# A change to a kernel

A Trainium2 kernel in Tile. Each change is traced through the code before it is run; then its result is given, and at the end why.

## The inputs

From the reference program:

~~~python
kernel_name = 'mk_macaron_d1_jaxref_r4_0ed17a'
~~~

The reference program's inputs, by name, type and shape:

~~~text
L0_attn_x: float32 [4, 1024, 512]
L0_attn_W_in: float32 [2048, 512]
L0_attn_conv_w: float32 [1024, 4]
L0_attn_conv_b: float32 [1024]
L0_attn_Wx: float32 [160, 1024]
L0_attn_dt_ln_w: float32 [128]
L0_attn_b_ln_w: float32 [16]
L0_attn_c_ln_w: float32 [16]
L0_attn_Wdt: float32 [1024, 128]
L0_attn_dt_bias: float32 [1024]
L0_attn_A: float32 [1024, 16]
L0_attn_D: float32 [1024]
L0_attn_Wout: float32 [512, 1024]
L0_ffn_gate_w: float32 [1408, 512]
L0_ffn_up_w: float32 [1408, 512]
L0_ffn_down_w: float32 [512, 1408]
L0_ffn_gate_s: float32 [1408]
L0_ffn_up_s: float32 [1408]
L0_ffn_down_s: float32 [512]
~~~

## The kernel

This version passes the check below.

~~~python
from contextlib import ExitStack
import concourse.bass as bass
import concourse.tile as tile
from concourse import mybir
from concourse.masks import make_identity
from concourse._compat import with_exitstack
F32 = mybir.dt.float32
AF = mybir.ActivationFunctionType
ALU = mybir.AluOpType
PSUM = bass.MemoryType.PSUM
P = 128
B, L, H = 4, 1024, 512
I, N, K, R = 1024, 16, 4, 128
INTER = 1408
EPS = 1e-5
KH = H // P
NI = I // P
NF = INTER // P
T = 256
J = T // P
CPB = L // T
NCS = B * CPB
Q = 32
S = P // Q
NS = N // S
BC = 2 * N
RO = R + BC
HEAD = 10
LEAD = 13
RING = 15
@with_exitstack
def macaron_kernel(ctx: ExitStack, tc: tile.TileContext, a: dict, out: bass.AP):
    nc = tc.nc
    const = ctx.enter_context(tc.tile_pool(name="const", bufs=1))
    small = ctx.enter_context(tc.tile_pool(name="small", bufs=4))
    p1 = ctx.enter_context(tc.tile_pool(name="p1", bufs=1))
    p2 = ctx.enter_context(tc.tile_pool(name="p2", bufs=2))
    p3 = ctx.enter_context(tc.tile_pool(name="p3", bufs=3))
    p4 = ctx.enter_context(tc.tile_pool(name="p4", bufs=4))
    p8 = ctx.enter_context(tc.tile_pool(name="p8", bufs=8))
    ring = ctx.enter_context(tc.tile_pool(name="ring", bufs=RING))
    dram = ctx.enter_context(tc.tile_pool(name="scratch", bufs=1, space=bass.MemoryType.DRAM))
    dram4 = ctx.enter_context(tc.tile_pool(name="scratch4", bufs=4, space=bass.MemoryType.DRAM))
    ps_a = ctx.enter_context(tc.tile_pool(name="ps_a", bufs=4, space=PSUM))
    ps_y = ctx.enter_context(tc.tile_pool(name="ps_y", bufs=1, space=PSUM))
    ps_m = ctx.enter_context(tc.tile_pool(name="ps_m", bufs=3, space=PSUM))
    yps = ps_y.tile([P, 2, T], F32, name="yps")
    ident = const.tile([P, P], F32, name="ident")
    make_identity(nc, ident)
    neg_half = const.tile([P, 4], F32, name="neg_half")
    nc.gpsimd.memset(neg_half, -0.5)
    fold = const.tile([P, Q], F32, name="fold")
    nc.vector.tensor_tensor(fold, ident[:, 0:Q], ident[:, Q : 2 * Q], ALU.add)
    for s in range(2, S):
        nc.vector.tensor_tensor(fold, fold, ident[:, s * Q : (s + 1) * Q], ALU.add)
    gate_s = const.tile([P, NF], F32, name="gate_s")
    up_s = const.tile([P, NF], F32, name="up_s")
    conv_w = const.tile([P, NI, K], F32, name="conv_w")
    conv_b = const.tile([P, NI], F32, name="conv_b")
    dt_b = const.tile([P, NI], F32, name="dt_b")
    d_w = const.tile([P, NI], F32, name="d_w")
    a_w = const.tile([P, NI * S, NS], F32, name="a_w")
    ln_w = const.tile([P, RO], F32, name="ln_w")
    ds2 = const.tile([P, H], F32, name="ds2")
    w_x = const.tile([P, NI, RO], F32, name="w_x")
    w_dt = const.tile([P, I], F32, name="w_dt")
    state = const.tile([P, NI * S, NS], F32, name="state")
    g_all = const.tile([P, NI, T], F32, name="g")
    back = const.tile([P, KH, K - 1], F32, name="back")
    def load_small():
        nc.scalar.dma_start(out=gate_s, in_=a["gate_s"])
        nc.scalar.dma_start(out=up_s, in_=a["up_s"])
        for t, n in ((conv_w, "conv_w"), (conv_b, "conv_b"), (dt_b, "dt_bias"), (d_w, "D"), (a_w, "A")):
            nc.scalar.dma_start(out=t, in_=a[n])
        for o, n, m in ((0, "dt_ln_w", R), (R, "b_ln_w", N), (R + N, "c_ln_w", N)):
            nc.scalar.dma_start(out=ln_w[:, o : o + m], in_=a[n].partition_broadcast(P))
        nc.scalar.dma_start(out=ds2, in_=a["down_s"].partition_broadcast(P))
        nc.vector.tensor_scalar(ds2, ds2, 0.5, None, ALU.mult)
    def load(**kw):
        return tc.keep_in_program_order(nc.sync.dma_start(**kw))
    def load_resident():
        load(out=w_x, in_=a["Wx"].rearrange("(k p) o -> p k o", p=P))
        load(out=w_dt, in_=a["Wdt"])
    class Work:
        def __init__(self, cost, vector, emit, blocks=(), until=None, settled=False):
            self.cost, self.vector, self.emit, self.settled = cost, vector, emit, settled
            self.blocks, self.until = blocks, until or self
    queue = []
    given, held = {}, {}
    def fetch():
        while queue and sum(map(len, held.values())) < LEAD:
            w = queue[0]
            got = given.setdefault(id(w), [])
            name, it = w.blocks[len(got)]
            t = ring.tile([P, H], F32, tag="w", name=f"w_{name}")
            load(out=t, in_=a[name][it])
            got.append(t)
            held.setdefault(id(w.until), []).append(t)
            if len(got) == len(w.blocks):
                queue.pop(0)
    stores = []
    def store(out, in_):
        stores.append([0, out, in_])
    def write(age=0):
        while stores and stores[0][0] >= age:
            _, out, in_ = stores.pop(0)
            load(out=out, in_=in_)
    pin = tc.keep_in_program_order
    deferred = []
    def defer(parts, emit):
        deferred.append([parts, emit])
    def passed(entries):
        for e in entries:
            e[0] -= 1
        while deferred and deferred[0][0] <= 0:
            deferred.pop(0)[1]()
    def settle():
        while deferred:
            deferred.pop(0)[1]()
    def do(w):
        if w.settled:
            settle()
        before = list(deferred) if w.cost else []
        if w.blocks:
            got = given.pop(id(w))
            assert len(got) == len(w.blocks)
            w.emit(got)
        else:
            w.emit()
        passed(before)
        held.pop(id(w), None)
        fetch()
        for x in stores:
            x[0] += 1
        write(2)
    NOTHING = Work(0, 0, lambda: None)
    def then(f, *args):
        return Work(0, 0, lambda: f(*args))
    def cols(t):
        return t.rearrange("p (k o) -> p k o", k=KH)
    x1 = [dram.tile([P, H], F32, name=f"x1_{r}") for r in range(B * L // P)]
    x2 = [dram.tile([P, H], F32, name=f"x2_{r}") for r in range(B * L // P)]
    def stats(src, name):
        stt = small.tile([P, nc.vector.BN_STATS_DIM], F32, tag="st", name=f"st{name}")
        mv = small.tile([P, nc.vector.BN_AGGR_DIM], F32, tag="mv", name=f"mv{name}")
        ve = small.tile([P, 1], F32, tag="ve", name=f"ve{name}")
        rs = small.tile([P, 1], F32, tag="rs", name=f"rs{name}")
        nb = small.tile([P, 1], F32, tag="nb", name=f"nb{name}")
        nc.vector.bn_stats(stt, src)
        nc.vector.bn_aggr(mv, stt)
        nc.gpsimd.tensor_scalar(ve, mv[:, 1:2], EPS, None, ALU.add)
        nc.gpsimd.tensor_tensor(rs, ve, neg_half[:, 0:1], ALU.pow)
        nc.gpsimd.tensor_scalar(nb, mv[:, 0:1], rs, -1.0, ALU.mult, ALU.mult)
        xn = p3.tile([P, H], F32, tag="xn", name=f"xn{name}")
        cell = [xn, lambda: pin(nc.scalar.activation(xn, src, AF.Identity, bias=nb, scale=rs))]
        defer(1, lambda: cell[1] and (cell[1](), cell.__setitem__(1, None)))
        return cell
    def flip(cell, dst, name, more=lambda: None):
        xn, norm = cell
        if norm:
            norm()
            cell[1] = None
        tp = ps_m.tile([P, KH, P], F32, tag="mm", name=f"tp{name}")
        for k in range(KH):
            nc.tensor.transpose(tp[:, k, :], xn[:, k * P : (k + 1) * P], ident)
        def out_of():
            pin(nc.scalar.copy(dst, tp))
            more()
        defer(1, out_of)
    class FFN:
        def __init__(self, name, halves):
            self.name, self.halves = name, halves
            self.n = len(halves) * T
            self.x = {}
        def load(self, h):
            if self.halves[h][0] == 2:
                settle()
                write()
            stage, c = self.halves[h]
            for j in range(J):
                r = c * J + j
                t = self.x[h, j] = p8.tile([P, H], F32, tag="xf", name=f"xf{self.name}_{h}_{j}")
                load(out=t, in_=a["x"][r * P : (r + 1) * P, :] if stage == 1 else x2[r])
        def stats(self, h, j):
            return stats(self.x[h, j], f"f{self.name}_{h}_{j}")
        def flip(self, xn, h, j):
            if not hasattr(self, "xT"):
                self.xT = p1.tile([P, KH, 2 * T], F32, tag="fxT", name=f"fxT{self.name}")
            o = h * T + j * P
            flip(xn, self.xT[:, :, o : o + P], f"f{self.name}_{h}_{j}")
        def product(self, name, it, t):
            o = ps_m.tile([P, 2 * T], F32, tag="mm", name=f"{name}{self.name}_{it}")
            w = cols(t)
            for k in range(KH):
                nc.tensor.matmul(
                    o[:, : self.n], lhsT=w[:, k, :], rhs=self.xT[:, k, : self.n],
                    start=(k == 0), stop=(k == KH - 1),
                )
            return o[:, : self.n]
        def gate(self):
            self.done = 0
            def part(it):
                def emit(w):
                    if it == 0:
                        self.hd = p1.tile([P, NF, 2 * T], F32, tag="hd", name=f"hd{self.name}")
                    gp = self.product("gate_w", it, w[0])
                    nc.scalar.activation(
                        self.hd[:, it, : self.n], gp, AF.Copy, scale=gate_s[:, it : it + 1]
                    )
                    if it % 4 == 3 or it == NF - 1:
                        h = self.hd[:, self.done : it + 1, : self.n]
                        nc.scalar.activation(h, h, AF.Silu)
                        self.done = it + 1
                return Work(KH * self.n, 0, emit, [("gate_w", it)], settled=it == 0)
            return [part(it) for it in range(NF)]
        def up(self):
            def part(it):
                def emit(w):
                    up = self.product("up_w", it, w[0])
                    h = self.hd[:, it, : self.n]
                    nc.vector.scalar_tensor_tensor(h, up, up_s[:, it : it + 1], h, ALU.mult, ALU.mult)
                return Work(KH * self.n, self.n, emit, [("up_w", it)])
            return [part(it) for it in range(NF)]
        def down(self):
            parts = [(h, j) for h in range(len(self.halves)) for j in range(J)]
            wd = []
            def part(h, j):
                def emit(w=None):
                    wd.extend(w or [])
                    nm = f"{self.name}_{h}_{j}"
                    op = ps_m.tile([P, H], F32, tag="mm", name=f"fo{nm}")
                    o = h * T + j * P
                    for it in range(NF):
                        nc.tensor.matmul(
                            op, lhsT=self.hd[:, it, o : o + P], rhs=wd[it],
                            start=(it == 0), stop=(it == NF - 1),
                        )
                    x = self.x[h, j]
                    tmp = p2.tile([P, H], F32, tag="tmp", name=f"tmp{nm}")
                    stage, c = self.halves[h]
                    r = c * J + j
                    def scaled():
                        pin(nc.vector.tensor_tensor(tmp, op, ds2, ALU.mult))
                        defer(1, added)
                    def added():
                        pin(nc.gpsimd.tensor_tensor(x, x, tmp, ALU.add))
                        store(x1[r] if stage == 1 else out[r * P : (r + 1) * P, :], x)
                    defer(1, scaled)
                return Work(NF * H, H, emit, [("down_w", it) for it in range(NF)] if h + j == 0 else ())
            r = [part(h, j) for h, j in parts]
            r[0].until, r[0].settled = r[-1], True
            return r
    st = {k: {} for k in range(NCS)}
    def prep_load(k):
        settle()
        write()
        for j in range(J):
            x = st[k]["xi", j] = p4.tile([P, H], F32, tag="xi", name=f"xi{k}_{j}")
            load(out=x, in_=x1[k * J + j])
    def prep_stats(k, j):
        return stats(st[k]["xi", j], f"m{k}_{j}")
    def prep_flip(k, j, xn):
        if j == 0:
            st[k]["xnT"] = p1.tile([P, KH, K - 1 + T], F32, tag="xnT", name=f"mxT{k}")
        xnT = st[k]["xnT"]
        def edges():
            if j == 0 and k % CPB == 0:
                pin(nc.gpsimd.memset(xnT[:, :, 0 : K - 1], 0.0))
            elif j == 0:
                pin(nc.gpsimd.tensor_copy(xnT[:, :, 0 : K - 1], back))
            if j == J - 1:
                pin(nc.gpsimd.tensor_copy(back, xnT[:, :, T : T + K - 1]))
        o = K - 1 + j * P
        flip(xn, xnT[:, :, o : o + P], f"m{k}_{j}", edges)
    def prep_conv(k):
        def part(i):
            def emit(w):
                if i == 0:
                    st[k]["u"] = p2.tile([P, NI, T], F32, tag="u", name=f"u{k}")
                u = st[k]["u"]
                hp = ps_m.tile([P, 512], F32, tag="mm", name=f"hp{k}_{i}")
                w = cols(w[0])
                for kk in range(KH):
                    nc.tensor.matmul(
                        hp[:, : K - 1 + T], lhsT=w[:, kk, :], rhs=st[k]["xnT"][:, kk, :],
                        start=(kk == 0), stop=(kk == KH - 1),
                    )
                nc.scalar.activation(
                    u[:, i, :], hp[:, 0:T], AF.Identity,
                    bias=conv_b[:, i : i + 1], scale=conv_w[:, i, 0:1],
                )
                def taps():
                    for q in range(1, K):
                        pin(nc.vector.scalar_tensor_tensor(
                            u[:, i, :], hp[:, q : q + T], conv_w[:, i, q : q + 1], u[:, i, :],
                            ALU.mult, ALU.add,
                        ))
                    if i == NI - 1:
                        defer(1, lambda: pin(nc.scalar.activation(u, u, AF.Silu)))
                defer(1, taps)
            return Work(KH * T, 4 * T, emit, [("W_in", i)], settled=i == 0)
        return [part(i) for i in range(NI)]
    def prep_params(k):
        d = st[k]
        sn = [None] * J
        parts = ((0, R), (R, N), (R + N, N))
        def product(j):
            def emit():
                if j == 0:
                    d["sp"] = ps_m.tile([P, J, T], F32, tag="mm", name=f"sp{k}")
                sp = d["sp"]
                for i in range(NI):
                    nc.tensor.matmul(
                        sp[:, j, :RO], lhsT=d["u"][:, i, j * P : (j + 1) * P], rhs=w_x[:, i, :],
                        start=(i == 0), stop=(i == NI - 1),
                    )
                if j == J - 1:
                    scaled(sp)
            return Work(NI * RO, H, emit, settled=j == 0)
        def scaled(sp):
            todo = []
            for j in range(J):
                nm = f"{k}_{j}"
                sq = p1.tile([P, RO], F32, tag="sq", name=f"sq{nm}")
                ss = small.tile([P, 3], F32, tag="ss", name=f"ss{nm}")
                rr = small.tile([P, 3], F32, tag="rr", name=f"rr{nm}")
                sn[j] = p2.tile([P, RO], F32, tag="sn", name=f"sn{nm}")
                for q, (o, m) in enumerate(parts):
                    nc.scalar.activation(
                        sq[:, o : o + m], sp[:, j, o : o + m], AF.Square, accum_out=ss[:, q : q + 1]
                    )
                nc.gpsimd.tensor_scalar(ss[:, 0:1], ss[:, 0:1], 1.0 / R, EPS, ALU.mult, ALU.add)
                nc.gpsimd.tensor_scalar(ss[:, 1:3], ss[:, 1:3], 1.0 / N, EPS, ALU.mult, ALU.add)
                nc.gpsimd.tensor_tensor(rr, ss, neg_half[:, 0:3], ALU.pow)
                todo.append((j, rr))
            def weigh():
                for j, rr in todo:
                    for q, (o, m) in enumerate(parts):
                        pin(nc.vector.scalar_tensor_tensor(
                            sn[j][:, o : o + m], sp[:, j, o : o + m], rr[:, q : q + 1],
                            ln_w[:, o : o + m], ALU.mult, ALU.mult,
                        ))
            defer(1, weigh)
        def turn():
            tsT = d["tsT"] = p1.tile([P, T], F32, tag="tsT", name=f"tsT{k}")
            bcT = p1.tile([BC, T], F32, tag="bcT", name=f"bcT{k}")
            t1 = ps_m.tile([P, 2, T], F32, tag="mm", name=f"t1{k}")
            for j in range(J):
                c = slice(j * P, (j + 1) * P)
                nc.tensor.transpose(t1[:, 0, c], sn[j][:, 0:R], ident)
                nc.tensor.transpose(t1[0:BC, 1, c], sn[j][:, R:RO], ident)
            nc.vector.tensor_copy(tsT, t1[:, 0, :])
            nc.vector.tensor_copy(bcT, t1[0:BC, 1, :])
            row = dram4.tile([BC // S, S, T], F32, tag="bcd", name=f"bcd{k}")
            load(out=row.rearrange("g s t -> (g s) t"), in_=bcT)
            bc = d["bc"] = p2.tile([P, BC // S, T], F32, tag="bc", name=f"bc{k}")
            for s in range(S):
                load(
                    out=bc[s * Q : (s + 1) * Q],
                    in_=row[:, s, :].unsqueeze(0).to_broadcast([Q, BC // S, T]),
                )
            d["ready"] = True
        return [product(j) for j in range(J)] + [NOTHING, Work(2 * J * P, H, turn, settled=True)]
    def head(k, i):
        d = st[k]
        nm = f"{k}_{i}"
        dp = ps_m.tile([P, 2, T], F32, tag="mm", name=f"dp{nm}")
        z = p1.tile([P, 2, T], F32, tag="z", name=f"z{nm}")
        e = p1.tile([P, 2, T], F32, tag="e", name=f"e{nm}")
        lg = p1.tile([P, 2, T], F32, tag="lg", name=f"lg{nm}")
        dd = p2.tile([P, 2, 2, T], F32, tag="dd", name=f"dd{nm}")
        de = dd[:, :, 0, :]
        for q in range(2):
            nc.tensor.matmul(
                dp[:, q, :], lhsT=w_dt[:, (i + q) * P : (i + q + 1) * P], rhs=d["tsT"],
                start=True, stop=True,
            )
        for q in range(2):
            nc.scalar.activation(z[:, q, :], dp[:, q, :], AF.Abs, bias=dt_b[:, i + q : i + q + 1])
            nc.scalar.activation(dd[:, q, 0, :], dp[:, q, :], AF.Relu, bias=dt_b[:, i + q : i + q + 1])
        nc.scalar.activation(z, z, AF.Exp, scale=-1.0)
        nc.scalar.activation(lg, z, AF.Ln, bias=1.0)
        def rest():
            pin(nc.gpsimd.tensor_scalar(e, z, 1.0, 1.0, ALU.add, ALU.subtract))
            pin(nc.gpsimd.tensor_tensor(e, e, z, ALU.subtract))
            pin(nc.gpsimd.tensor_tensor(lg, lg, e, ALU.subtract))
            pin(nc.gpsimd.tensor_tensor(de, de, lg, ALU.add))
            pin(nc.gpsimd.tensor_tensor(dd[:, :, 1, :], de, d["u"][:, i : i + 2, :], ALU.mult))
        d["rest", i] = rest
        d["dd", i] = dd[:, 0]
        d["dd", i + 1] = dd[:, 1]
    def rest(k, i):
        st[k]["rest", i]()
    def rows(k, i):
        row = st[k]["row", i] = dram4.tile([S, Q, 2 * T], F32, tag="row", name=f"row{k}_{i}")
        load(out=row.rearrange("j p t -> (j p) t"), in_=st[k]["dd", i].rearrange("p a t -> p (a t)"))
    def spread(k, i):
        rep = st[k]["rep", i] = p2.tile([P, S, 2, T], F32, tag="rep", name=f"rep{k}_{i}")
        for s in range(S):
            load(
                out=rep[s * Q : (s + 1) * Q].rearrange("p j a t -> p j (a t)"),
                in_=st[k]["row", i].rearrange("j p t -> p j t"),
            )
    def gate(k):
        def part(i):
            def emit(w):
                assert k == 0 or ("gated", i) in st[k - 1]
                gp = ps_m.tile([P, 512], F32, tag="mm", name=f"gp{k}_{i}")
                w = cols(w[0])
                for kk in range(KH):
                    nc.tensor.matmul(
                        gp[:, :T], lhsT=w[:, kk, :], rhs=st[k]["xnT"][:, kk, K - 1 :],
                        start=(kk == 0), stop=(kk == KH - 1),
                    )
                nc.scalar.copy(g_all[:, i, :], gp[:, :T])
                if i == NI - 1:
                    nc.scalar.activation(g_all, g_all, AF.Silu)
            return Work(KH * T, 0, emit, [("W_in", NI + i)])
        return [part(i) for i in range(NI)]
    def unit(k, i, g):
        d = st[k]
        rep = d["rep", i]
        first, last = k % CPB == 0, k % CPB == CPB - 1
        nm = f"{k}_{i}_{g}"
        b0 = i * S
        if g == 0:
            d["yp"] = yps[:, i % 2, :]
        yp = d["yp"]
        pr = p3.tile([P, S, T], F32, tag="pr", name=f"pr{nm}")
        for h in range(0, S, 2):
            hs = slice(h, h + 2)
            da = ps_a.tile([P, 2, T], F32, tag="da", name=f"da{nm}_{h}")
            sb = p4.tile([P, 2, T], F32, tag="sb", name=f"sb{nm}_{h}")
            for j in range(2):
                nc.scalar.activation(
                    da[:, j, :], rep[:, h + j, 0, :], AF.Exp, scale=a_w[:, b0 + h + j, g : g + 1]
                )
            nc.gpsimd.tensor_tensor(
                sb, rep[:, hs, 1, :], d["bc"][:, g : g + 1, :].to_broadcast([P, 2, T]), ALU.mult
            )
            for j in range(2):
                nc.vector.tensor_tensor_scan(
                    da[:, j, :], da[:, j, :], sb[:, j, :],
                    0.0 if first else state[:, b0 + h + j, g : g + 1], ALU.mult, ALU.add,
                )
            if not last:
                nc.scalar.copy(state[:, b0 + h : b0 + h + 2, g : g + 1], da[:, :, T - 1 : T])
            nc.vector.tensor_tensor(
                pr[:, hs, :], da, d["bc"][:, NS + g : NS + g + 1, :].to_broadcast([P, 2, T]), ALU.mult
            )
        summed.append((k, i, g, yp, pr))
    summed = []
    def add_up():
        k, i, g, yp, pr = summed.pop(0)
        for j in range(S):
            nc.tensor.matmul(
                yp[j * Q : (j + 1) * Q, :], lhsT=fold, rhs=pr[:, j, :],
                start=(g == 0), stop=(g == NS - 1),
            )
        if g == NS - 1:
            u = st[k]["u"][:, i, :]
            nc.vector.scalar_tensor_tensor(u, u, d_w[:, i : i + 1], yp, ALU.mult, ALU.add)
    def gated(k, i):
        u = st[k]["u"][:, i, :]
        nc.gpsimd.tensor_tensor(u, u, g_all[:, i, :], ALU.mult)
        st[k]["gated", i] = True
    def tail_load(k):
        for j in range(J):
            x = st[k]["xo", j] = p4.tile([P, H], F32, tag="xi", name=f"xo{k}_{j}")
            load(out=x, in_=x1[k * J + j])
    def tail(k):
        wo = []
        def part(j):
            def emit(w=None):
                wo.extend(w or [])
                assert all(("gated", i) in st[k] for i in range(NI))
                x = st[k]["xo", j]
                op = ps_m.tile([P, H], F32, tag="mm", name=f"op{k}_{j}")
                for i in range(NI):
                    nc.tensor.matmul(
                        op, lhsT=st[k]["u"][:, i, j * P : (j + 1) * P], rhs=wo[i],
                        start=(i == 0), stop=(i == NI - 1),
                    )
                nc.vector.tensor_tensor(x, x, op, ALU.add)
                store(x2[k * J + j], x)
            return Work(NI * H, H, emit, [("Wout", i) for i in range(NI)] if j == 0 else (), settled=j == 0)
        r = [part(j) for j in range(J)]
        r[0].until = r[-1]
        return r
    def weave(xs, by):
        r = []
        for n, w in enumerate(xs):
            r.append(w)
            r += by[n : n + 1]
        return r, by[len(xs) :]
    def flips(f, prep, halves=None):
        seq = []
        if f:
            seq = [(h, j) for h in (range(len(f.halves)) if halves is None else halves) for j in range(J)]
        if prep is not None:
            seq += [(None, j) for j in range(J)]
        xn = {}
        def begin(n):
            if n < len(seq):
                h, j = seq[n]
                xn[n] = prep_stats(prep, j) if h is None else f.stats(h, j)
        def start():
            begin(0)
            begin(1)
        def part(n):
            def emit():
                h, j = seq[n]
                if h is None:
                    prep_flip(prep, j, xn[n])
                else:
                    f.flip(xn[n], h, j)
                begin(n + 2)
            return Work(KH * P, H if n + 2 < len(seq) else 0, emit)
        return [Work(0, 2 * H, start)] + [part(n) for n in range(len(seq))]
    beside = {0: [(1, 1), (1, 2)]}
    for k in range(1, NCS):
        beside[k] = ([(1, k + 2)] if k + 2 < NCS else []) + ([(2, k - 2)] if k >= 2 else [])
    beside[NCS - 2].append((2, NCS - 3))
    beside[NCS - 1] = [(2, NCS - 2)]
    ffn = {k: FFN(k, beside[k]) for k in range(NCS)}
    def late(k):
        return k >= NCS - 2
    def before(k):
        f = ffn[k]
        for h in range(len(f.halves)):
            if not (late(k) and h == len(f.halves) - 1):
                f.load(h)
    def background(k):
        f = ffn[k]
        if k == 0:
            down, turn, params = f.down(), flips(None, 1), prep_params(1)
            ready[k] = params[-1]
            return (
                gate_0[7:] + f.up() + down[:J] + [then(prep_load, 1), turn[0]]
                + weave(down[J:], turn[1:])[0] + [then(before, 1)]
                + weave(prep_conv(1), flips(ffn[1], None))[0] + [NOTHING] + params
            )
        prep = k + 1 if k + 1 < NCS else None
        gates, out_of = gate(k), tail(k - 1)
        turn = flips(None, prep) if prep is not None else []
        conv = params = []
        if prep is not None:
            conv, params = prep_conv(prep), prep_params(prep)
            ready[k] = params[-1]
        parts = [then(tail_load, k - 1)]
        if prep is not None:
            parts.append(then(prep_load, k + 1))
        if late(k):
            parts += [out_of[0], out_of[1], then(f.load, len(f.halves) - 1)]
            own = flips(f, None, [len(f.halves) - 1])
            parts += [gates[0], own[0], gates[1], gates[2], own[1], gates[3], own[2]]
            p = turn + gates[4:]
        else:
            parts += turn[:1]
            p = [NOTHING] * 4 + gates + turn[1:] + out_of
        p = p + conv
        p = [p[n : n + 2] for n in range(0, len(p), 2)] + [[NOTHING]] * 4 + [[w] for w in params]
        turn = []
        if k + 1 < NCS:
            turn = flips(ffn[k + 1], None, range(len(ffn[k + 1].halves) - late(k + 1)))
        tiles = f.gate() + f.up()
        for n, w in enumerate(tiles):
            parts.append(w)
            for q in p[n : n + 1]:
                parts += q
            if n == NF and k + 1 < NCS:
                parts.append(then(before, k + 1))
            if n == len(tiles) - 2:
                parts += turn[:1]
        w, turn = weave(turn[1:2] + f.down(), [NOTHING] + turn[2:])
        return parts + w + turn
    ready = {}
    start = FFN("p", [(1, 0)])
    down, gate_0 = start.down(), ffn[0].gate()
    turn_f, turn_m = flips(ffn[0], None), flips(None, 0)
    front = flips(start, None) + start.gate() + [then(load_resident)] + start.up()
    front += [down[0], turn_f[0], down[1], then(prep_load, 0)] + turn_f[1:] + [gate_0[0], gate_0[1]]
    front += [turn_m[0], gate_0[2]] + turn_m[1:] + weave(prep_conv(0), gate(0))[0]
    front += weave(gate_0[3:7], prep_params(0))[0]
    beside_scan = [background(k) for k in range(NCS)]
    end = FFN("e", [(2, NCS - 1)])
    back_end = [then(tail_load, NCS - 1)] + tail(NCS - 1) + [then(end.load, 0)]
    back_end += flips(end, None) + end.gate() + end.up() + end.down()
    for w in front + [w for b in beside_scan for w in b] + back_end:
        if w.blocks:
            queue.append(w)
    start.load(0)
    load_small()
    fetch()
    ffn[0].load(0)
    ffn[0].load(1)
    for w in front:
        do(w)
    head(0, 0)
    rest(0, 0)
    for i in range(2):
        rows(0, i)
        spread(0, i)
    head(0, 2)
    rest(0, 2)
    units = NI * NS
    unit_t, unit_v = 3 * T // 2, S * 3 * T
    for k in range(NCS):
        more = k + 1 < NCS
        parts, n, done, vector = list(beside_scan[k]), 0, 0, 0
        total = sum(w.cost for w in parts) + units * unit_t
        total_v = sum(w.vector for w in parts) + units * unit_v
        upto = parts.index(ready[k]) + 1 if more else 0
        length = len(parts)
        def step():
            w = parts.pop(0)
            do(w)
            return w.cost, w.vector
        def ahead(tiles):
            return k + (i + tiles) // NI, (i + tiles) % NI
        for i in range(NI):
            for g in range(NS):
                unit(k, i, g)
                if i == 0 and k and not late(k):
                    gated(k - 1, NI - NS + g)
                if len(summed) > 1:
                    add_up()
                n += 1
                done, vector = done + unit_t, vector + unit_v
                while parts and (
                    done * total_v < vector * total
                    or (length - len(parts)) * (units - HEAD) < upto * min(n, units - HEAD)
                ):
                    c, v = step()
                    done, vector = done + c, vector + v
                k2, i2 = ahead(2)
                if i % 2 == 0 and g == 1 and k2 < NCS:
                    rows(k2, i2)
                    rows(k2, i2 + 1)
                k2, i2 = ahead(3)
                if i % 2 == 1 and g == 2 and k2 < NCS:
                    rest(k2, i2)
                if i % 2 == 1 and g == 1 and k2 < NCS:
                    while more and i2 == 0 and ready[k] in parts:
                        c, v = step()
                        done, vector = done + c, vector + v
                    head(k2, i2)
            k2, i2 = ahead(2)
            if k2 < NCS:
                spread(k2, i2)
            if i >= 4:
                gated(k, i - 4)
        add_up()
        if not more or late(k + 1):
            for i in range(NI - NS, NI):
                gated(k, i)
        for w in parts:
            do(w)
    for w in back_end:
        do(w)
    settle()
    write()
def _blocks(w):
    o, h = w.shape
    return w.reshape(o // P, P, h // P, P).transpose(0, 3, 2, 1)
def _columns(v):
    v = v.reshape(-1, P, *v.shape[1:])
    return v.swapaxes(0, 1)
def _scan_blocks(v):
    v = v.reshape(I // Q, Q, NS, S)
    return v.transpose(3, 1, 0, 2).reshape(P, I // Q, NS)
_LAYOUTS = {
    "x": ("L0_attn_x", lambda v: v.reshape(B * L, H)),
    "W_in": ("L0_attn_W_in", _blocks),
    "conv_w": ("L0_attn_conv_w", _columns),
    "conv_b": ("L0_attn_conv_b", _columns),
    "Wx": ("L0_attn_Wx", lambda v: v.T),
    "dt_ln_w": ("L0_attn_dt_ln_w", lambda v: v),
    "b_ln_w": ("L0_attn_b_ln_w", lambda v: v),
    "c_ln_w": ("L0_attn_c_ln_w", lambda v: v),
    "Wdt": ("L0_attn_Wdt", lambda v: v.T),
    "dt_bias": ("L0_attn_dt_bias", _columns),
    "A": ("L0_attn_A", _scan_blocks),
    "D": ("L0_attn_D", _columns),
    "Wout": ("L0_attn_Wout", lambda v: v.T.reshape(NI, P, H)),
    "gate_w": ("L0_ffn_gate_w", _blocks),
    "up_w": ("L0_ffn_up_w", _blocks),
    "down_w": ("L0_ffn_down_w", lambda v: v.T.reshape(NF, P, H)),
    "gate_s": ("L0_ffn_gate_s", _columns),
    "up_s": ("L0_ffn_up_s", _columns),
    "down_s": ("L0_ffn_down_s", lambda v: v),
}
def kernel(**inputs):
    import numpy as np
    import concourse.bacc as bacc
    from concourse.bass_utils import run_bass_kernel_spmd
    nc = bacc.Bacc("TRN2", target_bir_lowering=False, num_devices=1)
    arrays, aps = {}, {}
    for name, (given, layout) in _LAYOUTS.items():
        v = np.ascontiguousarray(layout(np.asarray(inputs[given])))
        arrays[f"in_{name}_dram"] = v
        aps[name] = nc.dram_tensor(f"in_{name}_dram", v.shape, mybir.dt.from_np(v.dtype), kind="ExternalInput").ap()
    out = nc.dram_tensor("out_0_dram", (B * L, H), F32, kind="ExternalOutput").ap()
    with tile.TileContext(nc) as tc:
        macaron_kernel(tc, aps, out)
    r = run_bass_kernel_spmd(nc, [arrays], core_ids=[0])
    return r.results[0]["out_0_dram"].reshape(B, L, H)
~~~

## The check

Each version is built for the chip and then run in the instruction-level simulator with its race detector on. The run must end, and the outputs must be finite and agree with the reference within bounds. A version can fail by a data race, a semaphore race, a deadlock, NaN or inf, wrong values, a read of memory that it has not written, or a refusal by the build. The simulator fills memory that was never written with NaN and refuses most reads of bytes that still belong to an earlier tile. Tile gives a tile its slot at its first write; tiles of one tag take their slots in the order in which the code first writes them, while other ready work may be reordered; a deadlock over slots is found when the kernel is built.

## Change 1, to the kernel above

~~~diff
--- before.py
+++ after.py
@@ -27,6 +27,8 @@
 RO = R + BC
 HEAD = 10
 LEAD = 13
+BEGUN = 7
+THREE = (1, 3, 5, 8, 10, 12)
 RING = 15
 @with_exitstack
 def macaron_kernel(ctx: ExitStack, tc: tile.TileContext, a: dict, out: bass.AP):
@@ -168,26 +170,25 @@
             more()
         defer(1, out_of)
     class FFN:
-        def __init__(self, name, halves):
-            self.name, self.halves = name, halves
-            self.n = len(halves) * T
+        def __init__(self, name, tiles):
+            self.name, self.tiles = name, tiles
+            self.n = len(tiles) * P
             self.x = {}
-        def load(self, h):
-            if self.halves[h][0] == 2:
+        def load(self):
+            if any(stage == 2 for stage, _ in self.tiles):
                 settle()
                 write()
-            stage, c = self.halves[h]
-            for j in range(J):
-                r = c * J + j
-                t = self.x[h, j] = p8.tile([P, H], F32, tag="xf", name=f"xf{self.name}_{h}_{j}")
-                load(out=t, in_=a["x"][r * P : (r + 1) * P, :] if stage == 1 else x2[r])
-        def stats(self, h, j):
-            return stats(self.x[h, j], f"f{self.name}_{h}_{j}")
-        def flip(self, xn, h, j):
+            for t, (stage, r) in enumerate(self.tiles):
+                if t in self.x:
+                    continue
+                x = self.x[t] = p8.tile([P, H], F32, tag="xf", name=f"xf{self.name}_{t}")
+                load(out=x, in_=a["x"][r * P : (r + 1) * P, :] if stage == 1 else x2[r])
+        def stats(self, t):
+            return stats(self.x[t], f"f{self.name}_{t}")
+        def flip(self, xn, t):
             if not hasattr(self, "xT"):
                 self.xT = p1.tile([P, KH, 2 * T], F32, tag="fxT", name=f"fxT{self.name}")
-            o = h * T + j * P
-            flip(xn, self.xT[:, :, o : o + P], f"f{self.name}_{h}_{j}")
+            flip(xn, self.xT[:, :, t * P : (t + 1) * P], f"f{self.name}_{t}")
         def product(self, name, it, t):
             o = ps_m.tile([P, 2 * T], F32, tag="mm", name=f"{name}{self.name}_{it}")
             w = cols(t)
@@ -222,23 +223,20 @@
                 return Work(KH * self.n, self.n, emit, [("up_w", it)])
             return [part(it) for it in range(NF)]
         def down(self):
-            parts = [(h, j) for h in range(len(self.halves)) for j in range(J)]
             wd = []
-            def part(h, j):
+            def part(t):
                 def emit(w=None):
                     wd.extend(w or [])
-                    nm = f"{self.name}_{h}_{j}"
+                    nm = f"{self.name}_{t}"
                     op = ps_m.tile([P, H], F32, tag="mm", name=f"fo{nm}")
-                    o = h * T + j * P
                     for it in range(NF):
                         nc.tensor.matmul(
-                            op, lhsT=self.hd[:, it, o : o + P], rhs=wd[it],
+                            op, lhsT=self.hd[:, it, t * P : (t + 1) * P], rhs=wd[it],
                             start=(it == 0), stop=(it == NF - 1),
                         )
-                    x = self.x[h, j]
+                    x = self.x[t]
                     tmp = p2.tile([P, H], F32, tag="tmp", name=f"tmp{nm}")
-                    stage, c = self.halves[h]
-                    r = c * J + j
+                    stage, r = self.tiles[t]
                     def scaled():
                         pin(nc.vector.tensor_tensor(tmp, op, ds2, ALU.mult))
                         defer(1, added)
@@ -246,8 +244,8 @@
                         pin(nc.gpsimd.tensor_tensor(x, x, tmp, ALU.add))
                         store(x1[r] if stage == 1 else out[r * P : (r + 1) * P, :], x)
                     defer(1, scaled)
-                return Work(NF * H, H, emit, [("down_w", it) for it in range(NF)] if h + j == 0 else ())
-            r = [part(h, j) for h, j in parts]
+                return Work(NF * H, H, emit, [("down_w", it) for it in range(NF)] if t == 0 else ())
+            r = [part(t) for t in range(len(self.tiles))]
             r[0].until, r[0].settled = r[-1], True
             return r
     st = {k: {} for k in range(NCS)}
@@ -482,7 +480,8 @@
                         start=(i == 0), stop=(i == NI - 1),
                     )
                 nc.vector.tensor_tensor(x, x, op, ALU.add)
-                store(x2[k * J + j], x)
+                if k + 1 < NCS:
+                    store(x2[k * J + j], x)
             return Work(NI * H, H, emit, [("Wout", i) for i in range(NI)] if j == 0 else (), settled=j == 0)
         r = [part(j) for j in range(J)]
         r[0].until = r[-1]
@@ -493,51 +492,53 @@
             r.append(w)
             r += by[n : n + 1]
         return r, by[len(xs) :]
-    def flips(f, prep, halves=None):
-        seq = []
-        if f:
-            seq = [(h, j) for h in (range(len(f.halves)) if halves is None else halves) for j in range(J)]
+    def flips(f, prep):
+        seq = [(f, t) for t in range(len(f.tiles))] if f else []
         if prep is not None:
             seq += [(None, j) for j in range(J)]
         xn = {}
         def begin(n):
             if n < len(seq):
-                h, j = seq[n]
-                xn[n] = prep_stats(prep, j) if h is None else f.stats(h, j)
+                of, t = seq[n]
+                xn[n] = of.stats(t) if of else prep_stats(prep, t)
         def start():
             begin(0)
             begin(1)
         def part(n):
             def emit():
-                h, j = seq[n]
-                if h is None:
-                    prep_flip(prep, j, xn[n])
+                of, t = seq[n]
+                if of:
+                    of.flip(xn[n], t)
                 else:
-                    f.flip(xn[n], h, j)
+                    prep_flip(prep, t, xn[n])
                 begin(n + 2)
             return Work(KH * P, H if n + 2 < len(seq) else 0, emit)
         return [Work(0, 2 * H, start)] + [part(n) for n in range(len(seq))]
-    beside = {0: [(1, 1), (1, 2)]}
-    for k in range(1, NCS):
-        beside[k] = ([(1, k + 2)] if k + 2 < NCS else []) + ([(2, k - 2)] if k >= 2 else [])
-    beside[NCS - 2].append((2, NCS - 3))
-    beside[NCS - 1] = [(2, NCS - 2)]
+    first = [(1, r) for r in range(J, NCS * J)]
+    second = [(2, r) for r in range((NCS - 1) * J)]
+    beside = {}
+    for k in range(NCS):
+        m = 3 if k in THREE else 4
+        ones = min(len(first), 4 if k == 0 else 3 if k == 1 else 2)
+        twos = m - ones
+        beside[k] = [first.pop(0) for _ in range(ones)] + [second.pop(0) for _ in range(twos)]
+        done_1 = NCS * J - len(first)
+        assert done_1 >= min(NCS, k + 3) * J
+        assert all(r < (k - 1) * J for stage, r in beside[k] if stage == 2)
+    last = second + [(2, r) for r in range((NCS - 1) * J, NCS * J)]
     ffn = {k: FFN(k, beside[k]) for k in range(NCS)}
-    def late(k):
-        return k >= NCS - 2
-    def before(k):
-        f = ffn[k]
-        for h in range(len(f.halves)):
-            if not (late(k) and h == len(f.halves) - 1):
-                f.load(h)
+    def end_load():
+        for j in range(J):
+            end.x[len(end.tiles) - J + j] = st[NCS - 1]["xo", j]
+        end.load()
     def background(k):
         f = ffn[k]
         if k == 0:
             down, turn, params = f.down(), flips(None, 1), prep_params(1)
             ready[k] = params[-1]
             return (
-                gate_0[7:] + f.up() + down[:J] + [then(prep_load, 1), turn[0]]
-                + weave(down[J:], turn[1:])[0] + [then(before, 1)]
+                weave(gate_0[BEGUN:] + f.up(), gate(0))[0] + down[:J]
+                + [then(prep_load, 1), turn[0]] + weave(down[J:], turn[1:])[0] + [then(ffn[1].load)]
                 + weave(prep_conv(1), flips(ffn[1], None))[0] + [NOTHING] + params
             )
         prep = k + 1 if k + 1 < NCS else None
@@ -550,50 +551,44 @@
         parts = [then(tail_load, k - 1)]
         if prep is not None:
             parts.append(then(prep_load, k + 1))
-        if late(k):
-            parts += [out_of[0], out_of[1], then(f.load, len(f.halves) - 1)]
-            own = flips(f, None, [len(f.halves) - 1])
-            parts += [gates[0], own[0], gates[1], gates[2], own[1], gates[3], own[2]]
-            p = turn + gates[4:]
-        else:
-            parts += turn[:1]
-            p = [NOTHING] * 4 + gates + turn[1:] + out_of
-        p = p + conv
-        p = [p[n : n + 2] for n in range(0, len(p), 2)] + [[NOTHING]] * 4 + [[w] for w in params]
-        turn = []
-        if k + 1 < NCS:
-            turn = flips(ffn[k + 1], None, range(len(ffn[k + 1].halves) - late(k + 1)))
+        parts += turn[:1]
+        p = [NOTHING] * 4 + gates + turn[1:] + out_of + conv
         tiles = f.gate() + f.up()
+        p = [p[n : n + 2] for n in range(0, len(p), 2)]
+        p += [[NOTHING]] * 4 + [[w] for w in params]
+        turn = flips(ffn[k + 1], None) if k + 1 < NCS else []
         for n, w in enumerate(tiles):
             parts.append(w)
             for q in p[n : n + 1]:
                 parts += q
-            if n == NF and k + 1 < NCS:
-                parts.append(then(before, k + 1))
+            if n == len(tiles) - NF and k + 1 < NCS:
+                parts.append(then(ffn[k + 1].load))
+            if n == len(tiles) - NF and k + 1 == NCS:
+                parts.append(then(tail_load, k))
+                parts.append(then(end_load))
             if n == len(tiles) - 2:
                 parts += turn[:1]
         w, turn = weave(turn[1:2] + f.down(), [NOTHING] + turn[2:])
         return parts + w + turn
     ready = {}
-    start = FFN("p", [(1, 0)])
+    start = FFN("p", [(1, r) for r in range(J)])
     down, gate_0 = start.down(), ffn[0].gate()
     turn_f, turn_m = flips(ffn[0], None), flips(None, 0)
     front = flips(start, None) + start.gate() + [then(load_resident)] + start.up()
     front += [down[0], turn_f[0], down[1], then(prep_load, 0)] + turn_f[1:] + [gate_0[0], gate_0[1]]
-    front += [turn_m[0], gate_0[2]] + turn_m[1:] + weave(prep_conv(0), gate(0))[0]
-    front += weave(gate_0[3:7], prep_params(0))[0]
+    front += [turn_m[0], gate_0[2]] + turn_m[1:] + prep_conv(0)
+    front += weave(gate_0[3:BEGUN], prep_params(0))[0]
     beside_scan = [background(k) for k in range(NCS)]
-    end = FFN("e", [(2, NCS - 1)])
-    back_end = [then(tail_load, NCS - 1)] + tail(NCS - 1) + [then(end.load, 0)]
-    back_end += flips(end, None) + end.gate() + end.up() + end.down()
+    end = FFN("e", last)
+    turn = flips(end, None)
+    back_end = tail(NCS - 1) + turn + end.gate() + end.up() + end.down()
     for w in front + [w for b in beside_scan for w in b] + back_end:
         if w.blocks:
             queue.append(w)
-    start.load(0)
+    start.load()
     load_small()
     fetch()
-    ffn[0].load(0)
-    ffn[0].load(1)
+    ffn[0].load()
     for w in front:
         do(w)
     head(0, 0)
@@ -621,7 +616,7 @@
         for i in range(NI):
             for g in range(NS):
                 unit(k, i, g)
-                if i == 0 and k and not late(k):
+                if i == 0 and k:
                     gated(k - 1, NI - NS + g)
                 if len(summed) > 1:
                     add_up()
@@ -651,7 +646,7 @@
             if i >= 4:
                 gated(k, i - 4)
         add_up()
-        if not more or late(k + 1):
+        if not more:
             for i in range(NI - NS, NI):
                 gated(k, i)
         for w in parts:
~~~

### Trace

1. Hunks in diff order.
 - Constants `BEGUN = 7` and `THREE`.
 - `FFN` now holds a list of 128-row tiles, so `self.n` may be 384 instead of 256 or 512. `load`, `stats`, `flip` and `down` are indexed by tile (tags `xf`, `fxT`, `hd`, `mm`).
 - `tail` skips the store to `x2` for chunk 15.
 - `flips` loses its `halves` argument.
 - `beside` is rebuilt, `last` and `end_load` are new; `late` and `before` go.
 - `background(0)` takes `gate(0)` out of `front`. `background(k)` has one shape for all k >= 1, and k = 15 gains `tail_load(15)` and `end_load`.
 - `back_end` loses its loads.
 - The gating conditions drop `late`.

2. Tile lists. `first` holds rows 2..31 (30 entries) and `second` rows 0..29.
 - k=0: 4 ones, rows 2..5; `done_1` = 32-26 = 6 >= 6.
 - k=1: 3 ones; 9 >= 8.
 - k=2: 2 ones and twos 0,1; 11 >= 10, rows < 2.
 - k=3: 2 ones and two 2; 13 >= 12.
 - From k=2 to 12 the ones advance by two, always one above the bound.
 - Twos: k=4: 3,4; k=5: 5; k=6: 6,7; k=7: 8,9; k=8: 10; k=9: 11,12; k=10: 13; k=11: 14,15; k=12: 16.
 - k=13: `min(1, 2)` = 1 one (row 31) and twos 17..19, below 24; 32 >= 32.
 - k=14: twos 20..23, below 26. k=15: 24..27, below 28.
 - `last` is 28, 29, 30, 31.
 Every row occurs once per stage and both asserts hold.

3. Is x1 written before it is read? `prep_load(k + 1)` at the head of background k reads rows 2k+2 and 2k+3. The assert for k-1 gives at least 2(k+2) finished rows, which covers them. `prep_load` runs `settle()` and `write()` first, so the stores are emitted before the loads and Tile orders the DRAM tiles. In background 0, `down[:J]` finishes rows 2,3 immediately before `prep_load(1)`. `tail_load(15)` reads rows 30,31; row 31 comes from FFN 13, flushed by `prep_load(15)`.

4. Is x2 written before it is read? `ffn[k + 1].load` stands after tile n=11 of background k. The list `p` is 4 + 8 + 2 + 2 + 8 = 24 entries, so the two tail works are pair 7, after tile n=7. FFN k+1 reads rows below k*J, hence at most those of `tail(k-1)`, and `load` settles and writes for any stage 2. For k=15, `turn` and `conv` are empty, so `tail(14)` is pair 6, and `end_load` after n=11 reads x2[28], x2[29]. All in order.

5. Rows 30 and 31 now bypass DRAM. `end_load` sets `end.x[2]` and `end.x[3]` to `st[15]["xo", j]`, filled by the `tail_load` work just ahead. `back_end` begins with `tail(15)`, whose `nc.vector.tensor_tensor(x, x, op, ALU.add)` is not deferred, then the flips, so `bn_stats` sees the sum. `end` is a closure name assigned before any work runs. `load` skips present keys. Nothing reads x2[30] or x2[31]; they are never written.

6. Can the slots block?
 - Tag `xi`, 4 slots: xo13 and xi15 in background 14, then xo14 and xo15. The xo13 stores go out through `write(2)` and `settle(); write()` well before `tail_load(14)`; xi15 ends with its norm in background 14.
 - Tag `xf`, 8 slots: start 2 + FFN0 4 = 6, then FFN0 4 + FFN1 3 after start's stores. Later at most 4 + 4, with FFN k-1's stores issued many works earlier, on the same sync queue but ahead of the loads. The end needs 4 + 2.
 - Tag `u`, 2 slots: `conv(15)` takes u13's slot, and `out_of` precedes `conv` in `p`. Tag `xnT`, one slot: gates precede `turn[1:]`. `fxT` is rewritten only after `up`, `hd` only after `down`.
 No wait points forward.

7. Ring of weights. `queue` is filled from front, backgrounds, then `back_end`, the same order in which `do` runs them, so `gate(0)`'s new place is followed by its fetch order. Down needs 11 blocks and tail 8, both below LEAD = 13. The two tail parts stay adjacent (indices 14,15, or 12,13 for k=15), so nothing with blocks falls between them. Between down parts only blockless works occur. `assert len(got) == len(w.blocks)` holds.

8. Moved `gate(0)`: is `g_all` complete before `gated(0, 0)`? That call is at the end of i=4, after 20 units. Background 0 has 15 + 8 + 2 + 2 + 4 + 1 + 12 + 1 + 4 = 49 works, all counted in `upto`, so by n=20 at least 49*20/22 = 44 have run; the eighth gate is work 16. It reads xnT0, and `prep_flip(1)` follows later in the list.

9. `gate(k)` asserts `("gated", i) in st[k - 1]`. Elements 0..3 are gated inside scan k-1, 4..7 in units 0..3 of scan k, now for k=14 and 15 too. Gate 4 follows tiles 0..4.
 - For k=15: total cost about 96256, vector about 107008, ratio 0.90. After unit 1 the budget 2763 lets tiles 0 and 1 run; unit 2 adds tile 2, unit 3 gate 0, unit 4 gate 1 and tile 3. Gate 4 comes after unit 4.
 - With three tiles, tile cost is 1536, gate 4 stands near 11800, and a unit releases about 2050, so unit 5 or later; the count pace (about 57*n/22 works) reaches its place, about work 17, only near n = 6.
 The tail assert comes later still. Completion by unit 20 is ample: the last gate is near work 21 against over 50. For k=15, roughly 55000 - 7700 of work cost has run by then, past all gates.
 `if not more` gates 15's last four after the final `add_up()`, before `tail(15)`.

10. Shape 384: `o[:, : self.n]` is 1536 bytes, inside a 2 KiB bank, and the Trainium skill allows up to 512 fp32 columns per matmul. `hd[:, done:it+1, :384]` is a plain strided SBUF view; columns 384..511 are not read. `down` has three parts, reaching column 384.

11. PSUM in `front`: `prep_conv(0)` now runs without gates between. Each `hp` lives until the taps emitted after the next conv, so two of three `mm` slots are live. `prep_params` still settles first, after `gate_0[3]`, so the deferred Silu of `u` precedes its read. The weave with `gate_0[3:BEGUN]` is as before, and `gate_0[BEGUN:]` continues from 7. In `flips`, `xn` has at most the started pair plus the one being flipped against 3 slots.

12. Remaining names: `late`, `before` and `halves` have no surviving caller; `first` and `last` inside `unit` are locals. SBUF tile shapes and pool sizes do not change.

13. Weighing: no fault found. The riskiest new access is the end FFN reading `xo` tiles straight from SBUF; it is closed by `back_end = tail(NCS - 1) + turn + ...` with the undeferred add. Forecast: it should pass, the residual risk being the pacing asserts.

Verdict before the run: it passes the check (chance of passing: 88 in 100).

### Result

The version passed the check. It also gave the right result on a Trainium2 chip.

## Why change 1 passed

A near version produced NaN or inf:

~~~text
NonfiniteError: x1_2_120 has 65536 nan elements, 100%
~~~

From that version to this one:

~~~diff
--- before.py
+++ after.py
@@ -534,6 +534,14 @@
     def background(k):
         f = ffn[k]
+        if k == 0:
+            down, turn, params = f.down(), flips(None, 1), prep_params(1)
+            ready[k] = params[-1]
+            return (
+                weave(gate_0[BEGUN:] + f.up(), gate(0))[0] + down[:J]
+                + [then(prep_load, 1), turn[0]] + weave(down[J:], turn[1:])[0] + [then(ffn[1].load)]
+                + weave(prep_conv(1), flips(ffn[1], None))[0] + [NOTHING] + params
+            )
         prep = k + 1 if k + 1 < NCS else None
-        gates, out_of = gate(k), tail(k - 1) if k else []
+        gates, out_of = gate(k), tail(k - 1)
         turn = flips(None, prep) if prep is not None else []
         conv = params = []
@@ -541,14 +549,12 @@
             conv, params = prep_conv(prep), prep_params(prep)
             ready[k] = params[-1]
-        parts = []
-        if k:
-            parts.append(then(tail_load, k - 1))
+        parts = [then(tail_load, k - 1)]
         if prep is not None:
             parts.append(then(prep_load, k + 1))
         parts += turn[:1]
-        p = ([NOTHING] * 4 if k else []) + gates + turn[1:] + out_of + conv
-        tiles = f.gate() + f.up() if k else gate_0[BEGUN:] + f.up()
+        p = [NOTHING] * 4 + gates + turn[1:] + out_of + conv
+        tiles = f.gate() + f.up()
         p = [p[n : n + 2] for n in range(0, len(p), 2)]
-        p += [[NOTHING]] * min(4, len(tiles) - len(p) - len(params)) + [[w] for w in params]
+        p += [[NOTHING]] * 4 + [[w] for w in params]
         turn = flips(ffn[k + 1], None) if k + 1 < NCS else []
         for n, w in enumerate(tiles):
~~~

The weakest place was `prep_load(1)` in background 0. It reads `x1[2]` and `x1[3]`, which only FFN 0 writes: `beside[0]` holds stage 1 rows 2 to 5, while `start` covers rows 0 and 1.

The near version had no `k == 0` branch. With `parts = []`, `parts.append(then(prep_load, k + 1))` became the first work of background 0, ahead of the rest of FFN 0's gate, its up and its down. The `settle()` and `write()` inside `prep_load` could not help, since no store of row 2 had been made. The message names `x1_2` with 65536 NaN elements, which is 128*512, the whole tile: DRAM never written, NaN in the simulator.

Here the branch returns `... + f.up(), gate(0))[0] + down[:J] + [then(prep_load, 1), turn[0]]`. `down[:J]` computes rows 2 and 3. `settle()` then emits the deferred `scaled` and `added`, and `write()` emits both stores before the loads, so Tile sees read after write. For k >= 1 the early load is safe: `assert done_1 >= min(NCS, k + 3) * J`, taken at k-1, covers rows up to 2k+3.

The rule, that a scratch row's store must be emitted before its load, comes from the code; the message confirms it.

The trace in hindsight. The forecast was right. Step 3 decided it: it checked `x1` rows against the assert and singled out `down[:J]` immediately before `prep_load(1)`, the exact order the near version lacked.

One number in step 9 is off: "about 57*n/22 works" should be 56, from 3 + 20 tiles + 24 + 4 + 4 + 1. With gate 4 as work 17, the count pace forces it at n = 7, not "near n = 6"; the margin over the gating in units 1 to 4 only grows. The other counts hold: 49 works in background 0, 96256 and 107008 for k = 15, 24 entries in `p`.

The pass settles the pacing asserts left as residual risk. No step rested on left-out lines.

To carry over. When a pipeline's first trip gets a special schedule, or loses one, check for each scratch row it loads that the store of that row is already emitted, since the steady-state bound counts on a previous trip.
